# A change to a kernel

A Trainium2 kernel in raw Bass. Each change is traced through the code before it is run; then its result is given, and at the end why.

## The inputs

From the reference program:

~~~python
kernel_name = 'mk_flamingo_gated_d1_seqx_r4_0e168e'
~~~

The reference program's inputs, by name, type and shape:

~~~text
x: float32 [4, 1024, 256]
ctx_1024: float32 [4, 77, 256]
mask_BxS2_if1: int32 [4, 77]
g_xattn: float32 [1]
g_ffn: float32 [1]
L0_xattn_Wq: float32 [256, 256]
L0_xattn_Wk: float32 [256, 256]
L0_xattn_Wv: float32 [256, 256]
L0_xattn_Wo: float32 [256, 256]
L0_ffn_Wr: float32 [48, 256]
L0_ffn_W1: float32 [48, 4, 256, 256]
L0_ffn_b1: float32 [48, 4, 256]
L0_ffn_W2: float32 [48, 4, 256, 64]
L0_ffn_b2: float32 [48, 4, 64]
~~~

## The kernel

This version passes the check below. Parts that the changes do not touch are left out, as marked.

~~~python
from contextlib import ExitStack
import concourse.bass as bass
from concourse import mybir
F32 = mybir.dt.float32
BF16 = mybir.dt.bfloat16
I32 = mybir.dt.int32
U32 = mybir.dt.uint32
ALU = mybir.AluOpType
ACT = mybir.ActivationFunctionType
AX = mybir.AxisListType
one = bass.ds
P = 128
B, N, D = 4, 1024, 256
NK = 77
H, DK = 16, 16
DV = DK + 1
E, S, M, KO = 48, 4, 256, 64
KC = D // P
TOK = B * N
NT = TOK // P
CAP = int(1.5 * TOK / E)
# ... lines 22 to 24 left out
ROWS = 32
RG = P // ROWS
HR = ROWS // DK
WIDE = KC * HR * NK
PV_AT, LG_AT = WIDE, 512 - P
CH = 124
NCH = -(-FLAT // CH)
CHUNKS = (0, 1, 4, 2, 3)
HALF = N // 2
G2 = 64
LP = G2 + E
LT = 4
GT = LT // 2
NG = NT // LT
NL = 2 * NG
GB = NG // B
SORT = CAP.bit_length() - 1
ROUNDS = CAP // 8
RS = ROUNDS // LT
STEPS = NG * LT
W = 12
# ... lines 46 to 48 left out
XG = 8
NM = S * 2
MASKED = 1e30
TAKEN = -3e38
GROUPS = ((0, 4), (4, 8), (8, 10))
# ... lines 54 to 64 stand in the diff
V_KEPT_CTX = V_VALUES + KC
V_KEYS = V_KEPT_CTX + 1 + HR
V_BLOCKS = V_KEYS + NCH
V_PARAMS = V_BLOCKS + 3
C_IDENT, C_SHIFTED, C_EARLIER, C_HEADS, C_ALL = 2, 4, 6, 9, 14
C_READY = C_ALL + 11
# ... lines 71 to 77 stand in the diff
    return a, n, a // NK, (a + n - 1) // NK - a // NK + 1
def paced(e, piece):
    free = NM * (e - W) + 2 * min(piece, S - 1) + 2
    return max(free, NM + (NM * (E - W + 8) * ((S + 1) * (e - W) + piece)) // ((S + 1) * (E - W)))
def there(k, lag):
    return not isinstance(k, int) or 0 <= k - lag < NT
# ... lines 84 to 89 left out
def compare(dve, a, b, n, w, part):
    av, bv = (t[:, 0:n * CAP].rearrange("p (m t w) -> p m t w", t=2, w=w) for t in (a, b))
    return dve.tensor_tensor(bv[:, :, part, :], av[:, :, 0, :], av[:, :, 1, :], (ALU.max, ALU.min)[part])
# ... lines 93 to 98 stand in the diff
            return ctx.enter_context(nc.sbuf_tensor(name, shape, dt))
        score_ps = ctx.enter_context(nc.psum_tensor("score_ps", [P, 4, 512], F32))
        bank = [ctx.enter_context(nc.psum_tensor(f"bank{i}", [P, 512], F32)) for i in range(4)]
# ... lines 102 to 114 stand in the diff
        wq, wk, wv, wo = (proj[:, i * KC * D:(i + 1) * KC * D].rearrange("p (k n) -> p k n", k=KC) for i in range(4))
        keyroom = sb("keyroom", [P, 4928])
        kblk = keyroom[:, 0:B * KC * HR * NK].rearrange("p (a f) -> p a f", a=B * KC)
# ... lines 118 to 145 left out
        after = B * D + KC * B * NK
# ... lines 147 to 151 left out
        x2 = sb("x2", [P, 2, D])
        x2T = sb("x2T", [P, 2, KC, P])
        ln1 = [sb(f"ln1_{n}", [P, *w]) for n, w in (("st", (SETS, 6)), ("mv", (NT, 2)), ("var", (NT, 1)),
                                                    ("rstd", (NT, 2)))]
        mask_row, keep_row, scratch, kept_of = (
            t[0:NK].rearrange(how)[:, 0:B * NK].rearrange("p (b k) -> p b k", b=B)
            for t, how in ((o_sb, "p a d -> p (a d)"), (x2, "p a d -> p (a d)"), (x2T, "p a c t -> p (a c t)"),
                           (oT, "p a c t -> p (a c t)")))
        mask_row = mask_row.bitcast(I32)
        earlier = x2[0:NK].rearrange("p a d -> p (a d)")[:, B * NK:(B + 1) * NK]
        zeros = xn[:, 1, 0:NK]
        count, first_kept = (xn[0:NK, 0, i * B:(i + 1) * B] for i in range(2))
        ln2 = [sb(f"ln2_{n}", [P, 2, w]) for n, w in (("st", 6), ("mv", 2), ("var", 1), ("rstd", 2))]
        logit = sb("logit", [LP, GB * GT * P])
        work = sb("work", [LP, 3, GT * P])
# ... lines 167 to 175 stand in the diff
        for i in range(W - KEPT):
            if i < OVER_X:
                room = xall[:].rearrange("p n d -> p (n d)")[:, i * (W1S + W2S):(i + 1) * (W1S + W2S)]
# ... lines 179 to 183 left out
        slot_of = sb("slot_of", [P, E], U32)
        meta = sb("meta", [P, E, 2])
        hT = probT[:, :, 0:NM, :]
        xg = [xn[:, 0, :], xn[:, 1, :]] + [t[:, a].rearrange("p c t -> p (c t)") for t in (qT, oT, x2T) for a in range(2)]
        xgT, yo = xT, x2
        yT = o_sb[:].rearrange("p a (c t) -> p a c t", c=S // 2)
# ... lines 190 to 197 stand in the diff
        counts = sb("counts", [LP, 2, NG])
        cuts = sb("cuts", [LP, 2, NG])
        cnt = sb("cnt", [E, 2, NL])
        cut = sb("cut", [E, 2, NL])
        run = sb("run", [E, 4, NG + NL])
        small = sb("small", [E, 3, NL])
        need, avail, eq = small[:, 0, 0:1], small[:, 1, :], small[:, 2, :]
        free = keyroom[0:LP]
        at = [0]
        def take(n):
# ... lines 208 to 216 stand in the diff
        xt_ps, q_psum = bank[2][:, 0:D], bank[2][:, D:2 * D]
        ot_ps, y_psum = bank[3][:, 0:D], bank[3][:, D:2 * D]
        pv_psum, lg_psum = score_ps[:, 0:KC, PV_AT:PV_AT + HH * DV], score_ps[:, KC, LG_AT:]
        score_out = score_ps[:, :, 0:WIDE].rearrange("p g (c x) -> p g c x", c=KC)
        h_psum = [score_ps[:, 2 * v:2 * v + 2, :].rearrange("p a (m t) -> p (a m) t", t=P) for v in range(2)]
        def block_ps(i):
            _, n, _, nh = chunk(i)
            to = score_ps[0:n, i, :] if i < 4 else bank[3][0:n, :]
            return to[:, 0:KC * B * DV * nh].rearrange("p (c b w) -> p c b w", c=KC, b=B)
        block = ctx.enter_context(nc.Block())
        @block.sync
        def _(sp):
            def load_x(b, u):
                sp.dma_start(xpairs[:, 4 * b:4 * b + 4, u, :],
                             x[b, u * HALF:(u + 1) * HALF, :].rearrange("(j p) d -> p j d", p=P)
                             ).then_inc(x_in[2 * b + u], 16)
            def load_w1(e, *slices):
                for sl in slices or range(S):
                    sp.dma_start(w1[e % W][:, sl], W1[e][sl].rearrange("(p c) m -> p c m", c=KC)
                                 ).then_inc(w_in[e % W], 16)
            def load_w2(e):
# ... lines 238 to 244 stand in the diff
                    sp.dma_start(ctx_sb, ctx_in.rearrange("b k d -> k b d")).then_inc(s[sem], 16)
                else:
                    sp.dma_start(dst, src.rearrange("(k p) n -> p k n", p=P)).then_inc(s[sem], 16)
            load_x(0, 0)
            for i in range(1, 2 * B):
                load_x(i // 2, i % 2)
# ... lines 251 to 263 stand in the diff
                load_w2(e)
            sp.wait_ge(s["out_stored"], 16 * 2 * B)
# ... lines 266 to 271 stand in the diff
                    load_w1(e, sl)
                sp.wait_ge(s["h_act"], paced(e, S))
                sp.wait_ge(s["y2_ps"], e - W + 1)
                load_w2(e)
            sp.wait_ge(s["out_stored"], 16 * 2 * B)
        @block.gpsimd
        def _(pool):
            made = [0]
            def make(ins):
                made[0] += 1
                ins.then_inc(s["consts"], 1)
                pool.wait_ge(s["consts"], made[0])
            def affine(t, compare, fill, base, pattern, channel):
                make(pool.affine_select(out=t, in_=t, compare_op=compare, fill=fill, base=base, pattern=pattern,
# ... lines 286 to 309 left out
            make(pool.tensor_copy(both[0:E], ident[0:E, 0:E]))
            make(pool.tensor_copy(both[G2:LP], ident[0:E, 0:E]))
            assert made[0] == C_READY
            def rstd(n, i, w, ln, ready, last, mid, done):
                _, mv, var, to = ln
                pool.wait_ge(s[ready], last)
                pool.tensor_scalar(var[:, i:i + w, :], mv[:, i:i + w, 1:2], EPS, None, ALU.add).then_inc(s[mid], 1)
# ... lines 317 to 319 left out
            def normalise(t, u, ln, i, to, done):
                pool.tensor_scalar(to[:, u, :], xall[:, t, :], ln[1][:, i, 0:1], ln[3][:, i, 0:1], ALU.subtract,
                                   ALU.mult).then_inc(s[done], 1)
            def file(q, v):
# ... lines 324 to 331 stand in the diff
                v = t % 2
                pool.wait_ge(s["top_done"], t + 1)
                p = prob[:, v, :].rearrange("p (h k) -> p h k", h=H)
                pool.tensor_tensor(p, top[:, v, :].rearrange("p (h a) -> p h a", a=1).broadcast_to([P, H, NK]), p,
                                   ALU.subtract).then_inc(s["p_sub"], 1)
            def step(k):
                if there(k, GLAG):
# ... lines 339 to 341 left out
                    pool.tensor_scalar(ln2[3][:, t % 2, 1:2], ln2[1][:, t % 2, 0:1], ln2[3][:, t % 2, 0:1], -1.0, ALU.mult,
                                       ALU.mult).then_inc(s["rstd2"], 1)
# ... lines 344 to 350 left out
                if k + 1 < NT // SETS:
                    first_rstd(k + 1)
                if past(k, PICK + 1):
                    file(k - PICK - 1, (k - PICK - 1) % 2)
            first_rstd(0)
            for k in range(NT + GLAG):
                step(k)
            q = NT + GLAG - PICK - 1
            file(q, q % 2)
            assert q + 1 == STEPS - LT
            make(pool.iota(slot_i.bitcast(I32), pattern=[[1, CAP]], base=0, channel_multiplier=0))
            make(pool.iota(base_i.bitcast(I32), pattern=[[1, CAP]], base=0, channel_multiplier=NL * CAP))
            make(pool.memset(base_f, 0.0))
# ... lines 364 to 386 stand in the diff
                if e:
                    pool.wait_ge(s["scattered"], 16 * e)
# ... lines 389 to 410 stand in the diff
            prep = [0]
            def link(ins, more=False):
                prep[0] += 1
                ins.then_inc(s["v_prep"], 1)
                if not more:
                    dve.wait_ge(s["v_prep"], prep[0])
            link(dve.memset(bank[1][:], 0.0))
# ... lines 418 to 420 left out
            assert prep[0] == V_CTX
# ... lines 422 to 424 left out
            dve.wait_ge(s["consts"], C_EARLIER)
# ... lines 426 to 449 left out
            dve.wait_ge(s["consts"], C_HEADS)
# ... lines 451 to 456 left out
            def prepare_rest():
                for n, i in enumerate(CHUNKS):
                    if n in (0, 3):
                        dve.wait_ge(s["p_prep"], 6 if n else 5)
                    _, rows, _, nh = chunk(i)
# ... lines 462 to 471 left out
            def load_logits(g):
                dve.wait_ge(s["lg_sb"], LT * g + LT)
                dve.wait_ge(s["places"], ROUNDS * g)
                dve.tensor_copy(work[:, 0:1, :], logit_by_group[:, g % GB:g % GB + 1, :]).then_inc(s["loaded"], 1)
            def most_of(q, at, rr):
                r, v = RS * at + rr, at % 2
                if r == 0:
                    dve.wait_ge(s["loaded"], apart(dve, s, q // LT + 3))
                else:
                    dve.wait_ge(s["taken"], apart(dve, s, (ROUNDS - 1) * (q // LT) + r + 1))
                if rr == 0:
                    dve.wait_ge(s["filed"], apart(dve, s, 2 * q + 2))
                dve.max(m8[:, v, rr, :], work[:, r % 3, :]).then_inc(s["eight"], 1)
# ... lines 485 to 502 stand in the diff
                if g % 2 == 0:
                    for i in range(2):
                        dve.wait_ge(x_in[g + i], 16)
# ... lines 506 to 519 left out
            def weighted(t):
# ... lines 521 to 528 left out
                dve.tensor_tensor(o_sb[:, v, :].rearrange("p (c h d) -> p c h d", c=KC, d=DK), pv[:, :, :, 0:DK],
                                  inverse.broadcast_to([P, KC, HH, DK]), ALU.mult).then_inc(s["o_ready"], 1)
            def first_sum(t):
                dve.wait_ge(s["y_ps"], t + 1)
                dve.scalar_tensor_tensor(out=xall[:, t:t + 1, :], in0=y_psum.rearrange("p (a d) -> p a d", a=1),
                                         scalar=gate[:, 0:1], in1=xall[:, t:t + 1, :], op0=ALU.mult,
                                         op1=ALU.add).then_inc(s["x1_ready"], 1)
            def second_stats(t):
                dve.wait_ge(s["x1_ready"], t + 1)
                dve.bn_stats(ln2[0][:, t % 2, :], xall[:, t:t + 1, :]).then_inc(s["stat2"], 1)
# ... lines 539 to 625 stand in the diff
                    prepare_rest()
                step(k)
                if k + 1 < NT // SETS:
                    statistics(k + 1)
            for k in range(NT + SLAG, NT + GLAG):
                last_step(k)
            load_logits(NG - 1)
            for at in range(LT):
# ... lines 634 to 654 stand in the diff
                                 part), part == 0)
            then(dve.tensor_copy(lower, sort_b[G2:LP]))
            then(dve.tensor_tensor(best, sort_b[0:E], lower[:, ::-1], ALU.max))
            then(dve.tensor_reduce(lim[0:E, 0:1], best, AX.X, ALU.min), True)
            then(dve.tensor_reduce(lim[0:E, 1:2], best, AX.X, ALU.max))
            then(dve.tensor_scalar(lim[0:E, 1:2], lim[0:E, 1:2], -1.0, None, ALU.mult))
            then(dve.tensor_copy(lim[G2:LP], lim[0:E]))
            assert merged[0] == MERGE_LIM, merged[0]
            then(dve.tensor_scalar(above, lval[:], lim[:, 0:1], None, ALU.is_gt), True)
            then(dve.tensor_scalar(at_least, lval[:], lim[:, 0:1], None, ALU.is_ge))
            then(dve.tensor_reduce(counts[:, 0, :], above, AX.X, ALU.add), True)
            then(dve.tensor_reduce(counts[:, 1, :], at_least, AX.X, ALU.add))
            def by_list(t, half):
                return t[:].rearrange("p k (b u h) -> p k b u h", b=B, u=2)[:, :, :, half, :]
# ... lines 669 to 683 left out
            then(dve.tensor_tensor(run[:, 0, NG + 1:], ge[:, 0:NL - 1], gt[:, 0:NL - 1], ALU.subtract), True)
            then(dve.tensor_tensor(eq, ge, gt, ALU.subtract), True)
            then(dve.tensor_reduce(need, gt, AX.X, ALU.add))
            then(dve.tensor_scalar(need, need, -1.0, float(CAP), ALU.mult, ALU.add), True)
            dve.wait_ge(s["exp_done"], 1)
            then(dve.reciprocal(wz[0:E, 0:1], wz[0:E, 1:2]), True)
            sums(0, 1, avail)
            then(dve.tensor_tensor(wz[0:E, 0:1], wz[0:E, 0:1], gate[0:E, 1:2], ALU.mult), True)
            then(dve.tensor_scalar(avail, avail, -1.0, need, ALU.mult, ALU.add))
            then(dve.tensor_copy(wz[G2:LP, 0:1], wz[0:E, 0:1]), True)
            assert merged[0] == MERGE_SUM, merged[0]
            then(dve.scalar_tensor_tensor(out=avail, in0=avail, scalar=0.0, in1=eq, op0=ALU.max, op1=ALU.min))
            then(dve.tensor_tensor(run[:, 2, NG:], avail, gt, ALU.add))
            then(dve.tensor_scalar(cut[:, 1, :], run[:, 2, NG:], -1.0, float(CAP), ALU.mult, ALU.add), True)
# ... lines 698 to 709 stand in the diff
                dve.wait_ge(s["xg_ps"], e + 1)
                dve.tensor_copy(xgT[:, e % 2, :, :], bank[2][:, D * (e % 2):D * (e % 2) + D]
                                .rearrange("p (c t) -> p c t", c=KC)).then_inc(s["xg_sb"], 1)
            def biased(e):
# ... lines 714 to 716 left out
                for c in range(S // 2):
                    dve.tensor_scalar(yT[:, e % 2, c, :], bank[3 - 2 * (e % 2)][:, c * P:(c + 1) * P],
# ... lines 719 to 724 stand in the diff
                                  ).then_inc(s["yo_ready"], 1)
            turned(0)
# ... lines 727 to 735 left out
        def _(act):
            for dst, src, sem in (
                    (mask_row, mask.rearrange("(a b) k -> a b k", a=1).broadcast_to([NK, B, NK]), "mask_in"),
# ... lines 739 to 754 left out
            def step(k, u):
# ... lines 756 to 759 left out
                def probs_out(g):
                    t, v = k - DLAG, (u + DLAG) % 2
                    q0, q1 = GROUPS[g]
                    act.wait_ge(s["pt_ps"], 3 * t + g + 1)
                    act.activation(probT[0:CH, v, q0:q1, :], bank[g % 2][0:CH, 0:P * (q1 - q0)]
                                   .rearrange("p (q t) -> p q t", t=P), ACT.Copy).then_inc(s["pt_sb"], 1)
                if there(k, SLAG):
                    t, v = k - SLAG, (u + SLAG) % 2
                    act.wait_ge(s["s_ps"], t + 1)
                    if t >= 2:
                        act.wait_ge(s["pt_ps"], 3 * (t - 1))
# ... lines 771 to 779 left out
                if there(k, GLAG):
                    t, v = k - GLAG, (u + GLAG) % 2
                    if t >= 2:
                        act.wait_ge(s["x2T_ps"], t - 1)
                        act.wait_ge(x2_stored[v], 8 * (t - v))
# ... lines 785 to 795 left out
                if there(k, GLAG):
                    t, v = k - GLAG, (u + GLAG) % 2
                    act.wait_ge(s["lg_ps"], t + 1)
                    if t >= 8:
                        act.wait_ge(s["loaded"], t // LT + 1)
                    j = t // 2 % 4
                    act.activation(logit[G2 * v:G2 * v + E, j * P:j * P + P], lg_psum[G2 * v:G2 * v + E, :], ACT.Copy
# ... lines 803 to 807 left out
            for k in range(NT + GLAG):
                step(k, k % 2)
            act.wait_ge(s["merge"], MERGE_LIM)
            act.activation(expo, best, ACT.Exp, bias=lim[0:E, 1:2], accum_out=wz[0:E, 1:2]).then_inc(s["exp_done"], 1)
            act.activation(vexp, lval[:], ACT.Exp, bias=lim[:, 1:2]).then_inc(s["exp_done"], 1)
# ... lines 813 to 819 stand in the diff
                act.dma_start(rows[half], tab[G2 * half:G2 * half + E].rearrange("p (b h) c w -> p b (h c w)", b=B)
                              ).then_inc(s["table_stored"], 16)
# ... lines 822 to 830 left out
            act.wait_ge(s["table_stored"], 32)
        @block.tensor
        def _(pe):
            pe.wait_ge(s["ctx_in"], 16)
            pe.wait_ge(s["consts"], C_SHIFTED)
            for c in range(KC):
                for b in range(B):
                    mm = pe.transpose(score_ps[:, c, b * NK:(b + 1) * NK], ctx_sb[:, b, c * P:(c + 1) * P],
                                      ident[0:NK, 0:NK])
            mm.then_inc(s["p_prep"], 1)
            pe.wait_ge(s["v_prep"], V_CTX)
            pe.wait_ge(s["wv_in"], 16)
            for b in range(B):
                for k in range(KC):
                    mm = pe.matmul(bank[b][0:NK, 0:D], ctxT[:, k, b * NK:(b + 1) * NK], wv[:, k, :],
                                   start=(k == 0), stop=(k == KC - 1))
            mm.then_inc(s["p_prep"], 1)
            pe.wait_ge(s["v_prep"], V_KEPT)
            for c in range(KC):
                for b in range(B):
                    mm = pe.matmul(score_ps[:, c, b * NK:(b + 1) * NK], ctx_sb[:, b, c * P:(c + 1) * P],
                                   kept_of[:, b, :], start=True, stop=True)
            mm.then_inc(s["p_prep"], 1)
            pe.wait_ge(s["v_prep"], V_KEPT_CTX)
            pe.wait_ge(s["wk_in"], 16)
            for c in range(KC):
                for k in range(KC):
                    mm = pe.matmul(score_ps[:, 2 + c, 0:B * NK], wk[:, k, c * P:(c + 1) * P], kept_ctxT[:, k, :],
                                   start=(k == 0), stop=(k == KC - 1))
            mm.then_inc(s["p_prep"], 1)
            vheads = vaug.rearrange("p b (c h) d -> p c b h d", c=KC)
            for i in CHUNKS:
# ... lines 863 to 866 left out
                for h in range(nh):
                    at = CH - (NK * (h0 + h) - a)
                    mm = pe.matmul(block_ps(i)[:, :, :, h * DV:(h + 1) * DV], shifted[:, at:at + n],
                                   vheads[:, :, :, h0 + h, :], start=True, stop=True)
                if i in (CHUNKS[2], CHUNKS[-1]):
                    mm.then_inc(s["p_prep"], 1)
# ... lines 873 to 877 left out
            for c in range(2):
                for a in range(2):
                    mm = pe.transpose(bank[1][:, (2 * c + a) * 2 * E:(2 * c + a + 1) * 2 * E], b1_sb[:, a, c::2],
                                      ident[0:2 * E, 0:2 * E])
            mm.then_inc(s["p_prep"], 1)
            def turn(dst, src, v, done):
                for c in range(KC):
                    mm = pe.transpose(dst[:, c * P:(c + 1) * P], src[:, v, c * P:(c + 1) * P], ident[:])
                mm.then_inc(s[done], 1)
            def turn_probs(k, u, g):
# ... lines 888 to 895 left out
                for q in range(q0, q1):
                    a, n, _, _ = chunk(q % NCH)
                    a += FLAT * (q // NCH)
                    mm = pe.transpose(bank[g % 2][0:n, (q - q0) * P:(q - q0 + 1) * P], prob[:, v, a:a + n], ident[:])
                mm.then_inc(s["pt_ps"], 1)
# ... lines 901 to 905 left out
            def project(t):
                pe.wait_ge(s["oT_sb"], t + 1)
                for i in range(KC):
                    mm = pe.matmul(y_psum, oT[:, t % 2, i, :], wo[:, i, :], start=(i == 0), stop=(i == KC - 1))
                mm.then_inc(s["y_ps"], 1)
# ... lines 911 to 913 left out
            def logits(k, t):
# ... lines 915 to 920 left out
                for i in range(KC):
                    mm = pe.matmul(lg_psum[G2 * v:G2 * v + E, :], wrT[:, i, :], x2T[:, v, i, :],
                                   start=(i == 0), stop=(i == KC - 1))
                mm.then_inc(s["lg_ps"], 1)
            def values(k, c):
# ... lines 926 to 932 left out
                for q in range(NCH):
# ... lines 934 to 936 left out
                    mm = pe.matmul(pv_psum[:, c, h0 * DV:(h0 + nh) * DV], probT[0:n, v, c * NCH + q, :],
                                   vblk[0:n, t // 8, c * NCH + q, 0:nh * DV], start=(q == 0), stop=(q == NCH - 1),
                                   skip_group_check=True)
                mm.then_inc(s["pv_ps"], 1)
            def step(k, u):
                if there(k, SLAG):
# ... lines 943 to 951 left out
                    for c in range(KC):
                        for g in range(RG):
                            mm = pe.matmul(score_out[:, g, c, :], qT[ROWS * g:ROWS * (g + 1), v, c, :],
                                           kblk[ROWS * g:ROWS * (g + 1), t // 8 * KC + c, :], start=(c == 0),
                                           stop=(not masked and c == KC - 1), skip_group_check=True)
                    if masked:
                        for g in range(RG):
                            mm = pe.matmul(score_ps[:, g, 0:WIDE], ident16[:], causal[:].rearrange(
                                "p (h k) -> p h k", h=1).broadcast_to([P, KC * HR, NK]), start=False, stop=True,
                                skip_group_check=True)
                    mm.then_inc(s["s_ps"], 1)
# ... lines 963 to 968 left out
                if k < NT + SLAG:
# ... lines 970 to 974 left out
                    if there(k, TLAG):
                        t, v = k - TLAG, (u + TLAG) % 2
                        pe.wait_ge(s["xT_sb"], t + 1)
                        for c in range(KC):
                            for i in range(KC):
                                mm = pe.matmul(q_psum[:, c * P:(c + 1) * P], wq[:, i, c * P:(c + 1) * P], xT[:, v, i, :],
                                               start=(i == 0), stop=(i == KC - 1))
                        mm.then_inc(s["q_ps"], 1)
# ... lines 983 to 1008 left out
            for k in range(NT + GLAG):
                if k == SLAG:
# ... lines 1011 to 1018 stand in the diff
                    pe.wait_ge(s["xg_sb"], e - 1)
                for c in range(KC):
                    mm = pe.transpose(bank[2][:, D * (e % 2) + c * P:D * (e % 2) + (c + 1) * P], xg[e % XG][:, c::2],
                                      ident[:])
                mm.then_inc(s["xg_ps"], 1)
            def hidden(e, half):
                if half == 0:
                    pe.wait_ge(s["xg_sb"], e + 1)
                    pe.wait_ge(w_in[e % W], WLOADS * (e // W + 1))
                    if e >= 2:
                        pe.wait_ge(s["h_act"], NM * (e - 1))
                for m in range(NM // 2 * half, NM // 2 * (half + 1)):
                    sl, c = divmod(m, 2)
                    for k in range(KC):
                        mm = pe.matmul(h_psum[e % 2][:, m, :], w1[e % W][:, sl, k, c::2], xgT[:, e % 2, k, :],
                                       start=(k == 0), stop=(k == KC - 1))
                mm.then_inc(s["h_ps"], 1)
            def output(e):
# ... lines 1037 to 1039 left out
                for pair in range(S // 2):
                    for c in range(2):
                        for half in range(2):
                            sl = 2 * pair + half
                            mm = pe.matmul(bank[3 - 2 * (e % 2)][KO * half:KO * (half + 1), pair * P:(pair + 1) * P],
                                           w2[e % W][:, sl, c, :], hT[:, e % 2, 2 * sl + c, :],
                                           start=(c == 0), stop=(c == 1))
                mm.then_inc(s["y2_ps"], 1)
            def turn_back(e):
# ... lines 1049 to 1051 left out
                for c in range(S // 2):
                    mm = pe.transpose(bank[0][:, c * P:(c + 1) * P], yT[:, e % 2, c, :], ident[:])
                mm.then_inc(s["back_ps"], 1)
# ... lines 1055 to 1084 left out
~~~

## The check

Each version is built for the chip and then run in the instruction-level simulator with its race detector on. The run must end, and the outputs must be finite and agree with the reference within bounds. A version can fail by a data race, a semaphore race, a deadlock, NaN or inf, wrong values, a read of memory that it has not written, or a refusal by the build. The simulator fills memory that was never written with NaN and refuses most reads of bytes that still belong to an earlier tile.

## Change 1, to the kernel above

~~~diff
--- before.py
+++ after.py
@@ -54,11 +54,11 @@
 TLAG, SLAG, DLAG, OLAG, GLAG = 1, 2, 3, 4, 5
 SETS = NT // 8
 PICK = GLAG + LT
-META = 9
-AHEAD = 6
-LEAD = 3
-ORDERING = list(enumerate((level, stage, part) for level in range(3) for stage in range(SORT + 1)
-                          for part in range(2 if stage or level == 1 else 1)))
+META = 7
+EARLY = 5
+JUMP = 6
+FIRST = 6
+FOLD = 1 + 2 * SORT
 V_CTX = 1 + KC
 V_KEPT = V_CTX + 9
 V_VALUES = V_KEPT + 1 + B
@@ -71,7 +71,7 @@
 C_MERGE = C_READY + 5
 A_GATE = 1
 A_KEYS = A_GATE + HR
-MERGE_LIM, MERGE_SUM, MERGE_PLACE = 21, 39, 58
+MERGE_LIM, MERGE_SUM, MERGE_CUTS = 21, 39, 48
 def chunk(i):
     a = CH * i
     n = min(CH, FLAT - a)
@@ -93,6 +93,7 @@
 def build(nc, x, ctx_in, mask, g_xattn, g_ffn, Wq, Wk, Wv, Wo, Wr, W1, b1, W2, b2, out):
     normed = nc.dram_tensor("normed", [TOK, D], F32, kind="Internal").ap()
     table = nc.dram_tensor("table", [E * NL * CAP, 2], F32, kind="Internal").ap()
+    idtab = nc.dram_tensor("idtab", [E * NL * CAP, 1], U32, kind="Internal").ap()
     out_rows = out.rearrange("b n d -> (b n) d")
     with ExitStack() as ctx:
         def sb(name, shape, dt=F32):
@@ -102,13 +103,14 @@
         names = """ready ctx_in wk_in wv_in wts_in mask_in small_in consts v_prep a_prep p_prep
             stat1 aggr1 var1 rstd1 xn_ready xT_ps xT_sb q_ps q_sb s_ps top_done p_exp pt_ps pt_sb pv_ps den_done
             o_ready s_out p_sub oT_ps oT_sb y_ps x1_ready stat2 aggr2 var2 rstd2 x2_ready x2T_ps x2T_sb lg_ps lg_sb
-            loaded eight places taken filed out_stored premerge ids_done merge exp_done turn table_stored slots_ready
+            loaded eight places taken filed out_stored premerge tab_ids ids_stored merge exp_done turn table_stored slots_ready
             xg_ps xg_sb h_ps h_act y2_ps yT_sb back_ps yo_ready scattered""".split()
         s = {n: ctx.enter_context(nc.semaphore(n)) for n in names}
         x_in = [ctx.enter_context(nc.semaphore(f"x_in{i}")) for i in range(2 * B)]
         x2_stored = [ctx.enter_context(nc.semaphore(f"x2_stored{i}")) for i in range(2)]
         w_in = [ctx.enter_context(nc.semaphore(f"w_in{i}")) for i in range(W)]
         meta_in = [ctx.enter_context(nc.semaphore(f"meta_in{i}")) for i in range(W)]
+        first_in = [ctx.enter_context(nc.semaphore(f"first_in{i}")) for i in range(FIRST)]
         xg_in = [ctx.enter_context(nc.semaphore(f"xg_in{i}")) for i in range(XG)]
         xall = sb("xall", [P, NT, D])
         proj = sb("proj", [P, 4 * KC * D + B * KC * NCH * 3 * DV])
@@ -167,9 +169,10 @@
         m8 = sb("m8", [LP, 2, RS, 8])
         i8 = sb("i8", [LP, 2, RS, 8], U32)
         lval = sb("lval", [LP, NG, CAP])
-        lidx = sb("lidx", [LP, NG, CAP], BF16)
+        ids = sb("ids", [LP, NG, CAP], U32)
+        first = sb("first", [P, FIRST], U32)
         logit_by_group = logit[:].rearrange("p (h c) -> p h c", h=GB)
-        lval_by_step, lidx_by_step = (a[:].rearrange("p g (s w) -> p (g s) w", s=LT) for a in (lval, lidx))
+        lval_by_step, ids_by_step = (a[:].rearrange("p g (s w) -> p (g s) w", s=LT) for a in (lval, ids))
         w1 = [sb(f"w1_{i}", [P, S, KC, M])[:] for i in range(KEPT)]
         w2 = [sb(f"w2_{i}", [P, S, 2, KO])[:] for i in range(KEPT)]
         W1S, W2S = S * KC * M, S * 2 * KO
@@ -190,8 +193,7 @@
         listbase_i = sb("listbase_i", [LP, NG], I32)
         listbase = sb("listbase", [LP, NG])
         late = probT[0:LP].rearrange("p a q t -> p (a q t)")
-        ids_f = late[:, 0:NG * CAP].rearrange("p (l c) -> p l c", l=NG)
-        slot_i, base_i, slot_f, base_f = (late[:, NG * CAP + i * CAP:NG * CAP + (i + 1) * CAP] for i in range(4))
+        slot_i, base_i, slot_f, base_f = (late[:, i * CAP:(i + 1) * CAP] for i in range(4))
         both = sb("both", [LP, E])
         lim = sb("lim", [LP, 2])
         wz = sb("wz", [LP, 2])
@@ -208,9 +210,9 @@
             at[0] += n
             return free[:, at[0] - n:at[0]]
         above, at_least, vexp = (take(NG * CAP).rearrange("p (l c) -> p l c", l=NG) for _ in range(3))
-        ahead_a, ahead_b = take(3 * CAP), take(3 * CAP)
+        folds = take(CAP), take(CAP)
         sort_a, sort_b = take(CAP), take(CAP)
-        lower, expo, place = take(CAP)[0:E], take(CAP)[0:E], take(CAP)
+        lower, expo = take(CAP)[0:E], take(CAP)[0:E]
         best = sort_a[0:E]
         tab = prob[0:LP].rearrange("p a f -> p (a f)")[:, 0:NG * CAP * 2].rearrange("p (l c w) -> p l c w", l=NG, w=2)
         xpairs = xall[:].rearrange("p (n u) d -> p n u d", u=2)
@@ -238,7 +240,7 @@
                 sp.dma_start(w2[e % W], W2[e].rearrange("s (p c) k -> p s c k", c=2)).then_inc(w_in[e % W], 16)
             def store_normed(b, j, u):
                 sp.wait_ge(s["x2_ready"], 8 * b + 2 * j + u + 1)
-                sp.dma_start(normed[one((8 * b + j + 4 * u) * P, P)], x2[:, u, :]).then_inc(x2_stored[u], 16)
+                sp.dma_start(normed[(8 * b + j + 4 * u) * P:(8 * b + j + 4 * u + 1) * P], x2[:, u, :]).then_inc(x2_stored[u], 16)
             for dst, src, sem in ((wk, Wk, "wk_in"), (None, None, "ctx_in"), (wv, Wv, "wv_in"), (wq, Wq, "wts_in"),
                                   (wo, Wo, "wts_in")):
                 if dst is None:
@@ -251,13 +253,21 @@
             for e in range(KEPT):
                 load_w1(e)
                 load_w2(e)
-            with sp.Fori(0, B) as b:
-                with sp.Fori(0, 4) as j:
+            def store_ids(g):
+                sp.wait_ge(s["filed"], 2 * LT * (g + 1) + 4)
+                rows = idtab.rearrange("(e b u h c) w -> b h u e (c w)", e=E, b=B, u=2, h=GB)[g // GB][g % GB]
+                for half in range(2):
+                    sp.dma_start(rows[half], ids[G2 * half:G2 * half + E, g, :]).then_inc(s["ids_stored"], 16)
+            for b in range(B):
+                for j in range(4):
                     store_normed(b, j, 0)
                     store_normed(b, j, 1)
+                    t = 8 * b + 2 * j
+                    if t % LT == 2 and t >= PICK + 1:
+                        store_ids((t - PICK - 1) // LT)
                 for u in range(2):
-                    sp.dma_start(out[one(b, 1)][0][u * HALF:(u + 1) * HALF].rearrange("(j p) d -> p j d", p=P),
-                                 xpairs[:, one(4 * b, 4), u, :]).then_inc(s["out_stored"], 16)
+                    sp.dma_start(out[b][u * HALF:(u + 1) * HALF].rearrange("(j p) d -> p j d", p=P),
+                                 xpairs[:, 4 * b:4 * b + 4, u, :]).then_inc(s["out_stored"], 16)
             sp.wait_ge(s["lg_ps"], NT)
             for e in range(KEPT + OVER_X, W):
                 load_w1(e)
@@ -266,6 +276,8 @@
             for e in range(KEPT, KEPT + OVER_X):
                 load_w1(e)
                 load_w2(e)
+            for g in range((NT - PICK) // LT, NG):
+                store_ids(g)
             for e in range(W, E):
                 for sl in range(S):
                     sp.wait_ge(s["h_act"], paced(e, sl))
@@ -324,8 +336,8 @@
                 pool.wait_ge(s["places"], RS * q + RS)
                 pool.tensor_copy(lval_by_step[:, q:q + 1, :], m8[:, v:v + 1].rearrange("p a r w -> p a (r w)")
                                  ).then_inc(s["filed"], 1)
-                pool.tensor_copy(lidx_by_step[:, q:q + 1, :], i8[:, v:v + 1].rearrange("p a r w -> p a (r w)")
-                                 ).then_inc(s["filed"], 1)
+                pool.tensor_scalar(ids_by_step[:, q:q + 1, :], i8[:, v:v + 1].rearrange("p a r w -> p a (r w)"),
+                                   listbase[:, q // LT:q // LT + 1], None, ALU.add).then_inc(s["filed"], 1)
             def first_rstd(g):
                 rstd(g, SETS * g, SETS, ln1, "aggr1", SETS * g + SETS, "var1", "rstd1")
             def subtract_top(t):
@@ -364,23 +376,32 @@
             make(pool.tensor_copy(slot_f, slot_i.bitcast(I32)))
             make(pool.tensor_copy(base_f[0:E], base_i[0:E].bitcast(I32)))
             assert made[0] == C_MERGE
-            for q in range(STEPS - LT, STEPS):
+            file(STEPS - LT, 0)
+            def table_ids(a, b):
+                pool.wait_ge(s["filed"], 2 * LT * b + 4)
+                pool.tensor_copy(tab[:, a:b, :, 0].bitcast(U32), ids[:, a:b, :]).then_inc(s["tab_ids"], 1)
+            pool.wait_ge(s["pt_ps"], len(GROUPS) * NT)
+            table_ids(0, NG - 1)
+            for q in range(STEPS - LT + 1, STEPS):
                 file(q, q % 2)
-            pool.wait_ge(s["filed"], 2 * STEPS + 4)
-            pool.tensor_tensor(ids_f, lidx[:], listbase[:].rearrange("p (l a) -> p l a", a=1)
-                               .broadcast_to([LP, NG, CAP]), ALU.add).then_inc(s["ids_done"], 1)
-            pool.wait_ge(s["ids_done"], 1)
-            pool.tensor_copy(tab[:, :, :, 0].bitcast(U32), ids_f).then_inc(s["ids_done"], 1)
+            table_ids(NG - 1, NG)
+            def gather_ids(e):
+                pool.indirect_dma_start(first[:, e:e + 1], None, idtab,
+                                        bass.IndirectOffsetOnAxis(ap=slot_of[:, e:e + 1], axis=0)
+                                        ).then_inc(first_in[e], 16)
             def gather_meta(e):
                 pool.indirect_dma_start(meta[:, e, :], None, table,
                                         bass.IndirectOffsetOnAxis(ap=slot_of[:, e:e + 1], axis=0)
                                         ).then_inc(meta_in[e % W], 16)
             def gather_tokens(e):
-                pool.wait_ge(meta_in[e % W], 16 * (e // W) + 16)
+                if e < FIRST:
+                    pool.wait_ge(first_in[e], 16)
+                else:
+                    pool.wait_ge(meta_in[e % W], 16 * (e // W) + 16)
                 if e >= XG:
                     pool.wait_ge(s["xg_ps"], e - XG + 1)
-                pool.indirect_dma_start(xg[e % XG], None, normed,
-                                        bass.IndirectOffsetOnAxis(ap=meta[:, e, 0:1].bitcast(U32), axis=0)
+                rows = first[:, e:e + 1] if e < FIRST else meta[:, e, 0:1].bitcast(U32)
+                pool.indirect_dma_start(xg[e % XG], None, normed, bass.IndirectOffsetOnAxis(ap=rows, axis=0)
                                         ).then_inc(xg_in[e % XG], 16)
             def scatter(e):
                 pool.wait_ge(s["yo_ready"], e + 1)
@@ -389,22 +410,30 @@
                 pool.indirect_dma_start(out_rows, bass.IndirectOffsetOnAxis(ap=meta[:, e, 0:1].bitcast(U32), axis=0),
                                         yo[:, e % 2, :], None, compute_op=ALU.add).then_inc(s["scattered"], 16)
             pool.wait_ge(s["slots_ready"], 1)
-            pool.wait_ge(s["table_stored"], 32)
+            pool.wait_ge(s["ids_stored"], 16 * 2 * NG)
             for u in range(2):
                 pool.wait_ge(x2_stored[u], 16 * NT // 2)
+            for e in range(3):
+                gather_ids(e)
+            for e in range(4):
+                gather_tokens(e)
+                if e + 3 < FIRST:
+                    gather_ids(e + 3)
+            pool.wait_ge(s["table_stored"], 32)
+            gather_meta(0)
+            gather_tokens(4)
+            gather_meta(1)
             pool.wait_ge(s["out_stored"], 16 * 2 * B)
-            for e in range(LEAD):
-                gather_meta(e)
-            for e in range(AHEAD):
-                gather_tokens(e)
-                if e + LEAD < META:
-                    gather_meta(e + LEAD)
             for e in range(E):
-                if e + AHEAD < E:
-                    gather_tokens(e + AHEAD)
+                for i in range(e + EARLY + (e > JUMP), min(e + EARLY + 1 + (e >= JUMP), E)):
+                    gather_tokens(i)
                 scatter(e)
-                if e + META < E:
-                    gather_meta(e + META)
+                if e == 0:
+                    gather_meta(FIRST)
+                for i in range(e + META + (e > FIRST - 2), min(e + META + 1 + (e >= FIRST - 2), E)):
+                    gather_meta(i)
+                if e + 2 < FIRST:
+                    gather_meta(e + 2)
             pool.wait_ge(s["scattered"], 16 * E)
         @block.vector
         def _(dve):
@@ -485,18 +514,14 @@
             def take_out(q, at, rr):
                 r, v = RS * at + rr, at % 2
                 if r + 1 == ROUNDS:
-                    return places_of(q, at, rr)
+                    return
                 if r > 1:
                     dve.wait_ge(s["places"], apart(dve, s, RS * q + rr - 1))
                 dve.wait_ge(s["eight"], apart(dve, s, RS * q + rr + 1))
                 dve.match_replace(work[:, (r + 1) % 3, :], m8[:, v, rr, :], work[:, r % 3, :], TAKEN
                                   ).then_inc(s["taken"], 1)
             def places_of(q, at, rr):
-                if rr < 0:
-                    q, at, rr = q - 1, at - 1, rr + RS
                 r, v = RS * at + rr, at % 2
-                if r < 0:
-                    return
                 dve.wait_ge(s["eight"], apart(dve, s, RS * q + rr + 1))
                 dve.max_index(i8[:, v, rr, :], m8[:, v, rr, :], work[:, r % 3, :]).then_inc(s["places"], 1)
             def statistics(g):
@@ -539,87 +564,86 @@
             def second_aggr(t):
                 dve.wait_ge(s["stat2"], t + 1)
                 dve.bn_aggr(ln2[1][:, t % 2, :], ln2[0][:, t % 2, :]).then_inc(s["aggr2"], 1)
+            folded = [0]
+            def fold(n=1):
+                for i in range(folded[0], min(folded[0] + n, FOLD * (NG - 2))):
+                    l, stage, part = 1 + i // FOLD, (i % FOLD + 1) // 2, (i % FOLD + 1) % 2
+                    a, b = folds[(stage + 1) % 2], folds[stage % 2]
+                    if stage == 0:
+                        dve.wait_ge(s["filed"], 2 * LT * (l + 1) + 4)
+                    if i and (stage == 0 or part == 0):
+                        dve.wait_ge(s["premerge"], i)
+                    if stage == 0:
+                        ins = dve.tensor_tensor(b, a if l > 1 else lval[:, 0, :], lval[:, l, ::-1], ALU.max)
+                    else:
+                        ins = compare(dve, a, b, 1, CAP >> stage, part)
+                    ins.then_inc(s["premerge"], 1)
+                    folded[0] += 1
             def step(k):
                 q, at = k - PICK, (k - PICK) % LT
-                picking = k >= PICK
+                picking, folding = k >= PICK, k > PICK + 2 * LT
                 if there(k, SLAG):
                     tops(k - SLAG)
                 if picking:
                     if at == 0:
                         load_logits(q // LT)
                     most_of(q, at, 0)
+                    if folding:
+                        fold()
                     take_out(q, at, 0)
+                    places_of(q, at, 0)
                     most_of(q, at, 1)
-                    places_of(q, at, -1)
+                    if folding:
+                        fold()
                     take_out(q, at, 1)
-                    places_of(q, at, 0)
+                    places_of(q, at, 1)
                     most_of(q, at, 2)
                 if there(k, DLAG):
                     weighted(k - DLAG)
                 if picking:
-                    places_of(q, at, 1)
                     take_out(q, at, 2)
+                    places_of(q, at, 2)
                 if there(k, OLAG):
                     first_sum(k - OLAG)
                 if picking:
                     most_of(q, at, 3)
                 if there(k, OLAG):
                     second_stats(k - OLAG)
+                if folding:
+                    fold()
                 if picking:
-                    places_of(q, at, 2)
+                    take_out(q, at, 3)
                 if there(k, OLAG):
                     second_aggr(k - OLAG)
                 if picking:
-                    take_out(q, at, 3)
+                    places_of(q, at, 3)
+                if folding:
+                    fold()
             def last_step(k):
                 q, at = k - PICK, (k - PICK) % LT
                 most_of(q, at, 0)
-                places_of(q, at, -1)
+                fold()
                 take_out(q, at, 0)
-                order_some()
+                places_of(q, at, 0)
                 if there(k, OLAG):
                     first_sum(k - OLAG)
                 most_of(q, at, 1)
                 if there(k, OLAG):
                     second_stats(k - OLAG)
-                places_of(q, at, 0)
+                take_out(q, at, 1)
+                places_of(q, at, 1)
                 if there(k, OLAG):
                     second_aggr(k - OLAG)
-                take_out(q, at, 1)
-                order_some()
                 most_of(q, at, 2)
-                places_of(q, at, 1)
                 if there(k, DLAG):
                     weighted(k - DLAG)
+                fold()
                 take_out(q, at, 2)
-                order_some()
+                places_of(q, at, 2)
                 most_of(q, at, 3)
-                places_of(q, at, 2)
-                order_some()
+                fold()
                 take_out(q, at, 3)
-                order_some()
-            ordering = iter(ORDERING)
-            def order_some():
-                i, (level, stage, part) = next(ordering, (None, (None, None, None)))
-                if i is None:
-                    return
-                if i == 0:
-                    dve.wait_ge(s["filed"], 2 * (STEPS - 2 * LT) + 4)
-                elif part == 0:
-                    dve.wait_ge(s["premerge"], i)
-                a, b = (ahead_a, ahead_b) if stage % 2 else (ahead_b, ahead_a)
-                n = (3, 2, 1)[level]
-                if stage:
-                    ins = compare(dve, a, b, n, CAP >> stage, part)
-                elif level == 0:
-                    ins = dve.tensor_tensor(b[:].rearrange("p (n c) -> p n c", n=n), lval[:, 0:6:2, :],
-                                            lval[:, 1:6:2, ::-1], ALU.max)
-                elif part == 0:
-                    ins = dve.tensor_tensor(b[:, 0:CAP], a[:, 0:CAP], a[:, CAP:2 * CAP][:, ::-1], ALU.max)
-                else:
-                    dve.wait_ge(s["filed"], 2 * (STEPS - LT) + 4)
-                    ins = dve.tensor_tensor(b[:, CAP:2 * CAP], a[:, 2 * CAP:3 * CAP], lval[:, 6, ::-1], ALU.max)
-                ins.then_inc(s["premerge"], 1)
+                places_of(q, at, 3)
             statistics(0)
             for k in range(NT + SLAG):
                 if k == 2:
@@ -634,21 +658,22 @@
                 for rr in range(RS):
                     q = STEPS - LT + at
                     most_of(q, at, rr)
-                    places_of(q, at, rr - 1)
+                    fold()
                     take_out(q, at, rr)
-                    order_some()
-                    order_some()
-            assert next(ordering, None) is None
+                    places_of(q, at, rr)
+                    if at > 1:
+                        fold()
+            assert folded[0] == FOLD * (NG - 2)
             merged = [0]
             def then(ins, more=False):
                 merged[0] += 1
                 ins.then_inc(s["merge"], 1)
                 if not more:
                     dve.wait_ge(s["merge"], merged[0])
-            dve.wait_ge(s["premerge"], len(ORDERING))
+            dve.wait_ge(s["premerge"], FOLD * (NG - 2))
             dve.wait_ge(s["filed"], 2 * STEPS + 4)
             dve.wait_ge(s["consts"], C_MERGE)
-            then(dve.tensor_tensor(sort_a, ahead_b[:, 0:CAP], lval[:, NG - 1, ::-1], ALU.max))
+            then(dve.tensor_tensor(sort_a, folds[SORT % 2], lval[:, NG - 1, ::-1], ALU.max))
             for stage in range(SORT):
                 for part in range(2):
                     then(compare(dve, *((sort_b, sort_a) if stage % 2 else (sort_a, sort_b)), 1, CAP >> stage + 1,
@@ -698,12 +723,10 @@
             sums(2, 3, cut[:, 0, :])
             for half in range(2):
                 then(dve.tensor_copy(of_half(cuts, half), by_list(cut, half)), half == 0)
+            assert merged[0] == MERGE_CUTS, merged[0]
             for g in range(NG):
                 then(dve.tensor_scalar(above[:, g, :], slot_f, cuts[:, 0, g:g + 1], cuts[:, 1, g:g + 1], ALU.is_ge,
-                                       ALU.mult), g + 1 < NG)
-            then(dve.tensor_reduce(place, above.rearrange("p l c -> p c l"), AX.X, ALU.add))
-            then(dve.tensor_tensor(place, place, base_f, ALU.add))
-            assert merged[0] == MERGE_PLACE, merged[0]
+                                       ALU.mult), True)
             dve.wait_ge(s["turn"], 1)
             dve.tensor_copy(slot_of[:], bank[0][:, 0:E]).then_inc(s["slots_ready"], 1)
             def turned(e):
@@ -719,6 +742,8 @@
                                       b2T[:, c, e:e + 1], None, ALU.add).then_inc(s["yT_sb"], 1)
             def weigh(e):
                 dve.wait_ge(s["back_ps"], e + 1)
+                if e < FIRST:
+                    dve.wait_ge(meta_in[e], 16)
                 if e >= 2:
                     dve.wait_ge(s["scattered"], 16 * (e - 1))
                 dve.tensor_scalar(yo[:, e % 2, :], bank[0][:, 0:D], meta[:, e, 1:2], None, ALU.mult
@@ -813,7 +838,7 @@
             act.wait_ge(s["exp_done"], 2)
             act.wait_ge(s["merge"], MERGE_SUM)
             act.activation(tab[:, :, :, 1], vexp, ACT.Copy, scale=wz[:, 0:1]).then_inc(s["exp_done"], 1)
-            act.wait_ge(s["ids_done"], 2)
+            act.wait_ge(s["tab_ids"], 2)
             act.wait_ge(s["exp_done"], 3)
             rows = table.rearrange("(e b u c) w -> u e b (c w)", e=E, b=B, u=2)
             for half in range(2):
@@ -1011,8 +1036,12 @@
                     pe.wait_ge(s["v_prep"], V_PARAMS)
                     pe.wait_ge(s["consts"], C_ALL)
                 step(k, k % 8)
-            pe.wait_ge(s["merge"], MERGE_PLACE)
-            pe.matmul(bank[0][:, 0:E], place, both[:], start=True, stop=True).then_inc(s["turn"], 1)
+            pe.wait_ge(s["consts"], C_MERGE)
+            pe.matmul(bank[0][:, 0:E], base_f, both[:], start=True, stop=False)
+            for g in range(NG):
+                pe.wait_ge(s["merge"], MERGE_CUTS + g + 1)
+                mm = pe.matmul(bank[0][:, 0:E], above[:, g, :], both[:], start=False, stop=(g + 1 == NG))
+            mm.then_inc(s["turn"], 1)
             def turn_tokens(e):
                 pe.wait_ge(xg_in[e % XG], 16 * (e // XG) + 16)
                 if e >= 2:
~~~

### Trace

1. The hunks, in order:
   - Constants: META 7, EARLY 5, JUMP 6, FIRST 6, FOLD 1+2*SORT; MERGE_CUTS replaces MERGE_PLACE.
   - DRAM `idtab`; semaphores `tab_ids`, `ids_stored`, `first_in`.
   - `ids` U32 replaces `lidx`; new `first`; `late` re-cut.
   - `folds` replaces the `ahead` pair; `place` goes.
   - SP: loops unrolled, `store_ids` added inside the loop and after it.
   - Pool: `file` writes ids; `table_ids`; `gather_ids`; a new gather order.
   - Vector: `fold` replaces `order_some`; `places_of` is no longer delayed; the cuts go to PE; `weigh` waits on `meta_in`.
   - Act waits on `tab_ids`; PE accumulates the places in bank[0].

2. Constants: TOK=4096, NT=32, CAP=int(6144/48)=128, SORT=7, ROUNDS=16, RS=4, NG=8, NL=16, GB=2, STEPS=32, GLAG=5, PICK=9, FOLD=15. The kept assertion `q + 1 == STEPS - LT` gives q=32+5-9-1=27 and 28=32-4, so PICK is indeed 9.

3. `filed`: two increments per step, with an offset of 4. That offset also appears in the old `2 * STEPS + 4`, and `most_of` waits for 2q+2, which is step q-2 plus 4. The initial increments are left out, but their count is fixed by these lines. `file` adds `listbase` ([LP,1] F32) to U32 `i8`. All five `make` calls between C_READY and C_MERGE are shown, so `listbase` is not made there and its writer is among the left-out setup lines. Sums stay below 4096, exact in fp32.

4. Can `fold` deadlock? There are four calls per step for k=18..33 (64), three for k=34..36 (73), then 4+4+8+8=24, giving 97 calls against 90, so the assertion holds. Waits: i=0 at k=18 needs filed 20, file(7), Pool step 17. i=15, last at k=21, needs file(11), Pool step 21, whose places come from Vector step 20. i=30 at k=25 needs file(15); Vector step 24 has already supplied the aggr2 of tile 20. i=60, first at k=33, needs file(23), with `tops(31)` already issued. i=75 falls in the last phase after q=27's places. None waits on a later Vector instruction in the printed lines. Parity: stage 0 writes folds[0] and, for l > 1, reads folds[1]; stage 7 writes folds[1]=folds[SORT%2], which the merge reads. `premerge` orders each stage.

5. Places on PE: `base_f` is memset over LP rows and filled by C_MERGE, which PE waits for. Each `above[:, g]` increments `merge` to 48+g+1, and PE waits for exactly that. The first matmul has start=True and the rest accumulate in one group on bank[0]. By the Trainium skill's PSUM page, the first clears the bits and the others add. This closes.

6. `table_ids(0, 7)` waits for filed 60, which file(27) gives. It writes `prob` bytes after pt_ps 96, so every transpose of `prob` has completed. The second call waits for 68. Act waits for `tab_ids` 2. This closes.

7. Gather order: ids 0..2, then tokens 0..3 with ids 3,4,5; meta 0, token 4, meta 1. Loop e=0: token 5 (first_in[5]), scatter 0, meta 6, 7, 2. e=1: token 6 after meta 6, then meta 8 and 3. e=4: meta 11, 12. e=6: tokens 11 and 12; e=7: token 13. Every index appears once. `weigh` waits on `meta_in[e]` for e<6. This closes.

8. SP: which groups does `store_ids` get? In the loop t=8b+2j, with `if t % LT == 2 and t >= PICK + 1`, so t=10,14,18,22,26,30. The argument `(t - PICK - 1) // LT` gives 0,1,2,3,4 and (30-10)//4=5. So groups 0..5 are stored in the loop. Each waits for file(4g+3), Pool step 13+4g, while tile 11+4g is already handed over, so nothing blocks.

9. After the loop: `for g in range((NT - PICK) // LT, NG)`. (32-9)//4=23//4=5, so the range is 5,6,7. Group 5 is therefore stored a second time. Both halves of `rows = idtab...[2][1]` are the same DRAM bytes from the same `ids` rows.

10. Does anything order the two stores of group 5? Between them SP waits on `lg_ps` and on `out_stored`, and issues weight loads. No SP instruction waits on `ids_stored`. The last two `out_stored` DMAs were issued after the first store, but the Trainium skill's DMA page says completion is not FIFO per issuing engine and that two DMAs through one engine are not ordered. So two writes to the same idtab bytes may stand unordered.

11. Count: six plus three groups, two DMAs each, is 18 DMAs, or 288 on `ids_stored`. Pool waits for `16 * 2 * NG` = 256. The wait can be met by more than one mix of increments amounting to sixteen DMAs, for instance with both halves of group 7 outstanding. `gather_ids` reads idtab, including group 7's rows, so that read is unordered against the last stores as well. `slots_ready` orders the filing in SBUF, not the landing of SP's DMAs in DRAM. The values would probably still be right, since the repeated data is identical and the merge is long.

12. Ranking: the doubled store is certain on every schedule, as its indices are static. The overlapping write to idtab comes first, when SP issues the second store of group 5. The ambiguous 256 wait on Pool and the unordered gather follow. The forecast is a data race on idtab, with a semaphore race on `ids_stored` as the close alternative.

Verdict before the run: it fails with a data race (chance of passing: 10 in 100).

### Result

The version failed with a semaphore race.

~~~text
SemaphoreRace: Pool (I-1181) waits for semaphore $151 ids_stored >= 256, which can be met by SP (I-191) (incremented it to 176), SP (I-192) (incremented it to 192), SP (I-218) (incremented it to 208), SP (I-219) (incremented it to 224), SP (I-221) (incremented it to 240), SP (I-222) (incremented it to 256) and also by SP (I-191) (incremented it to 176), SP (I-192) (incremented it to 192), SP (I-221) (incremented it to 240), SP (I-222) (incremented it to 256), SP (I-224) (incremented it to 272), SP (I-225) (incremented it to 288): on hardware the wait may pass after either.
~~~

## Trying a fix

Steps 8, 9 and 11 found this. SP's I-191 and I-192 (176, 192) are group 5's stores in the loop, I-218 and I-219 repeat them, and I-221 to I-225 store groups 6 and 7, reaching 288 where Pool's I-1181 counts 256. The second range must start at 6.

~~~diff
--- before.py
+++ after.py
@@ -277,5 +277,5 @@
                 load_w1(e)
                 load_w2(e)
-            for g in range((NT - PICK) // LT, NG):
+            for g in range((NT - PICK + 1) // LT, NG):
                 store_ids(g)
             for e in range(W, E):
~~~

The start becomes 24 // 4 = 6, so the loop stores groups 0 to 5 and the tail 6 and 7. Sixteen DMAs give exactly 256, every one is needed by Pool's wait, and no idtab bytes are written twice. No new wait or space is added. The remaining risk is a second fault in the new gather order or the folds that this race hid; the printed counts there agree. Chance of passing: 86 in 100.

The patched version passed the check.

The run confirms that starting the second range at 6 removes the semaphore race and that no second fault shows in the simulator; the patched version was not run on a chip. The patch cures the fault and gives up nothing: every group is still stored, once. Stopping the stores in the batch loop at group 4 should do too, but would issue group 5 later; that was not run. Raising Pool's wait alone would leave the double store.

## Why change 1 failed

The rule is the checker's, here among equal DMA increments that Pool does not yet know: an increment that a wait does not count is safe only when it is ordered after the wait or after the increments that the wait counted. Nothing orders the surplus stores in either way. Before the change there was no `ids_stored`: Pool waited on `table_stored` for 32, which is exactly Act's two table stores.

A chip is exposed too: the Trainium skill's DMA page says that completion is not FIFO per issuing engine and that only the full count shows landed data. Even in issue order, groups 0 to 5, group 5 again and group 6 make up the 256, so `gather_ids` could read `idtab` before group 7 arrives. How likely that is was not measured.

The trace in hindsight. Steps 8, 9 and 11 reached the cause with the right numbers. The wrong steps are 10, which took the `out_stored` wait to give no order between the two group 5 stores, and 12, which ranked "The overlapping write to idtab" above "The ambiguous 256 wait".

Step 12 assumed that the pair of writes was unordered and would be reported before the wait. Step 11 already held a fault that the printed lines settle: a threshold below the semaphore's total, with nothing that orders the surplus DMAs after the wait or after the counted ones.

The message names the wait and no pair of writes. The two group 5 stores were both issued in this run, as the counts 176 to 224 show, and were not reported as a data race. Step 10's ground for calling them unordered does not hold, and both write the same bytes from the same rows. The patched version issues group 5 once, so it does not have the fault.

To carry over. When stores are split between a loop and a remainder loop, list the indices that each issues and compare total increments with the wait's threshold: if more arrive than it asks for, the waiter does not already know enough of them to meet it, and nothing orders the surplus after the wait or after the counted increments, forecast the semaphore race.
